# A change to a kernel

A Trainium2 kernel in raw Bass. Each change is traced through the code before it is run; then its result is given, and at the end why.

## The inputs

From the reference program:

~~~python
kernel_name = 'mk_conv_preact_d4_conv_nhwc192_r2_9f517b'
~~~

The reference program's inputs, by name, type and shape:

~~~text
x: float32 [4, 32, 32, 96]
L0_conv_in_proj_weight: float32 [384, 96]
L0_conv_out_proj_weight: float32 [96, 192]
L0_conv_x_proj_weight: float32 [4, 44, 192]
L0_conv_dt_projs_weight: float32 [4, 192, 12]
L0_conv_dt_projs_bias: float32 [4, 192]
L0_conv_A_logs: float32 [768, 16]
L0_conv_Ds: float32 [768]
L0_conv_out_norm_weight: float32 [192]
L0_conv_out_norm_bias: float32 [192]
L2_conv_in_proj_w: float32 [384, 96]
L2_conv_in_proj_b: float32 [384]
L2_conv_conv_w: float32 [192, 1, 3, 3]
L2_conv_conv_b: float32 [192]
L2_conv_x_proj_w: float32 [38, 192]
L2_conv_dt_proj_w: float32 [192, 6]
L2_conv_dt_proj_b: float32 [192]
L2_conv_A_log: float32 [192, 16]
L2_conv_Ds: float32 [192]
L2_conv_ln_g: float32 [192]
L2_conv_ln_b: float32 [192]
L2_conv_out_proj_w: float32 [96, 192]
L2_conv_out_proj_b: float32 [96]
L3_conv_in_proj_weight: float32 [384, 96]
L3_conv_out_proj_weight: float32 [96, 192]
L3_conv_x_proj_weight: float32 [4, 44, 192]
L3_conv_dt_projs_weight: float32 [4, 192, 12]
L3_conv_dt_projs_bias: float32 [4, 192]
L3_conv_A_logs: float32 [768, 16]
L3_conv_Ds: float32 [768]
L3_conv_out_norm_weight: float32 [192]
L3_conv_out_norm_bias: float32 [192]
~~~

## The kernel

This version passes the check below. Parts that the changes do not touch are left out, as marked.

~~~python
from contextlib import ExitStack, contextmanager
import concourse.bass as bass
from concourse import mybir
F32 = mybir.dt.float32
BF16 = mybir.dt.bfloat16
ALU = mybir.AluOpType
ACT = mybir.ActivationFunctionType
B, H, W, C = 4, 32, 32, 96
L = H * W
DI = 192
NS = 16
HALF = 512
BLK = 64
NBLK = DI // BLK
NP = NS // 2
# ... lines 16 to 27 left out
def group_norm(nc, name, x_cm, g_cm, group_mean):
    with cleared(nc) as (ctx, sems):
        def sb(n, shape):
            return ctx.enter_context(nc.sbuf_tensor(f"{name}_{n}", shape, F32))
# ... lines 32 to 88 left out
def motif_layer(nc, x_cm, g_cm, ident, cols):
    with cleared(nc) as (ctx, sems):
        def sb(n, shape=(128, W, C)):
            return ctx.enter_context(nc.sbuf_tensor(f"motif_{n}", list(shape), F32))
# ... lines 93 to 154 left out
        def _(dve):
# ... lines 156 to 201 left out
            def edge_sums(edge, view, own, right, diag, cross, base):
                for n, (pe_, po_) in enumerate(((right, own), (own, right), (diag, own), (own, diag), (cross, own))):
                    to = view(edge, n)
# ... lines 205 to 226 left out
TURN_TILES = 2 * NP * NBLK
GROUPS = 2 * NP
DECAYS, STATES, READS = 3, 3, 2
ACT_LAG, DVE_LAG = 4, 3
# ... lines 231 to 233 left out
PREPARE = [{("u", 0): (5, 6), ("u", 1): (8, 9), ("bc", 0): (10, 11), ("dt", 0): (22, 24), ("dt", 1): (30, 31),
            ("dt", 2): (32, 33), ("sum", 0): (34, 35), ("u", 2): (36, 37), ("sum", 1): (39, 40), ("sum", 2): (42, 43)},
           {("u", 0): (4, 5), ("u", 1): (7, 8), ("bc", 0): (10, 11), ("dt", 0): (14, 16), ("dt", 1): (18, 20),
            ("dt", 2): (22, 24), ("u", 2): (26, 27), ("sum", 0): (28, 29), ("sum", 1): (31, 32), ("sum", 2): (36, 37)}]
ACT_SOFTPLUS = [{("exp", 0): 28, ("log", 0): 29, ("one", 0): 30, ("less", 0): 31, ("relu", 0): 33, ("exp", 1): 36,
                 ("log", 1): 37, ("one", 1): 38, ("less", 1): 39, ("exp", 2): 39, ("log", 2): 40, ("relu", 1): 41,
                 ("one", 2): 41, ("less", 2): 42, ("relu", 2): 44},
# ... lines 241 to 248 stand in the diff
FILL, FILL_FIRST = 1, 8
FILL_AFTER = {(("z", 1), 1): 4, (("var", 0), 1): 0, (("out", 0), 0): 0, (("out", 0), 1): 0, (("sum", 2), 1): 0,
              (("sum", 1), 0): 0}
# ... lines 252 to 254 left out
    return sorted((t, key, i) for key, ts in table.items() for i, t in enumerate(ts))
HEAD_SIDES = side_uses(1, False)
TAIL_SIDES = [s for s in side_uses(0, True) if s[1] in FINISH]
class SideBank:
    def __init__(self):
        self.at = {(r, f): {(key, i): n for n, (_, key, i) in enumerate(side_uses(r, f))}
                   for r, f in ((0, False), (0, True), (1, False))}
        first, later, second = (len(self.at[k]) for k in ((0, False), (0, True), (1, False)))
        self.second, self.image = second, later + second
# ... lines 264 to 269 left out
def cross_scan_layer(nc, name, x_cm, g_cm, ident, cols_e, hbm, rank, eps):
    DIRS, NT = 2, TURN_TILES
    NJ = DIRS * NBLK // 2
    bank = SideBank()
    with cleared(nc) as (ctx, sems):
        def sb(n, shape, dt=F32):
            return ctx.enter_context(nc.sbuf_tensor(f"{name}_{n}", shape, dt))
# ... lines 277 to 308 left out
        sq_a, sq_b, gate_a, gate_b, y_a, y_b, more = (
            sb(n, [128, L]) for n in ("sq_a", "sq_b", "gate_a", "gate_b", "y_a", "y_b", "more"))
        e_of, l_of = (y_a, sq_a, gate_a), (y_b, sq_b, gate_b)
        delta = sb("delta", [128, NJ, L])
        du_01 = sb("du_01", [128, NJ - 1, L])
        du = [du_01[:, 0, :], du_01[:, 1, :], u[:, NJ - 1, :]]
        delta2 = sb("delta2", [128, DIRS * NBLK, L])
        du2 = sb("du2", [128, DIRS * NBLK, L])
        decay = sb("decay", [128, DECAYS - 1, L])
        state = sb("state", [128, STATES, L])
        read = sb("read", [128, READS, L])
        c_rows = sb("c_rows", [128, 2, L])
# ... lines 321 to 327 stand in the diff
         multiplied, y_added, bc_stored, y_free, y_out, rooted, silued, gated, x_added) = (
            sem(s) for s in (
                "weights", "cleared_w", "set_up", "consts", "side_ready", "side_free", "sp_abs", "sp_exp", "sp_log",
                "sp_one", "sp_less", "sp_gap", "sp_relu", "sp_du", "decay_ready",
                "scanned", "injected", "injected_c", "b_ready", "multiplied", "y_added", "bc_stored", "y_free", "y_out", "rooted",
                "silued", "gated", "x_added"))
        delta2_in = [sem(f"delta2_in{q}") for q in range(DIRS * NBLK)]
        du2_in = [sem(f"du2_in{q}") for q in range(DIRS * NBLK)]
        c_in = [sem(f"c_in{d}") for d in range(2)]
        b_in = [sem(f"b_in{d}") for d in range(2)]
        PER_BLOCK = 16 * 2
        MULT0, SCAN0, SUM0, INJECT0, READY0 = NBLK + 1, DECAYS, READS, 1, 2
        class Turn:
# ... lines 341 to 350 left out
            def use(self, key, i):
                return self.table[key, i] + self.base
        class Head:
            next, next_image, next_order, done_image, finish = 0, 0, 0, None, False
            sides = HEAD_SIDES
            def use(self, key, i):
                return [(k, h) for _, k, h in HEAD_SIDES].index((key, i))
        class Tail:
            done_image, finish = B - 1, True
            sides = TAIL_SIDES
            base = bank.base(B, 0, False)
            def use(self, key, i):
                return self.base + [(k, h) for _, k, h in TAIL_SIDES].index((key, i))
# ... lines 364 to 369 left out
        def wait_side(eng, n):
            eng.wait_ge(side_free, n + 2)
        block = ctx.enter_context(nc.Block())
        tiles = [(d, p, c) for d in range(DIRS) for p in range(NP) for c in range(NBLK)]
        n_setup = 4 + 1 + 2 + 4 + 4 + 2
        @block.sync
        def _(sp):
            sp.wait_ge(cleared_w, 1)
            for t, src in loads:
                sp.dma_start(t[tuple(slice(None) for _ in t.shape)], src).then_inc(weights, 16)
# ... lines 380 to 386 stand in the diff
                    sp.dma_start(du2[to, q, :], du[j][rows, :]).then_inc(du2_in[q], 16)
            def store_bc(turn):
                wait_side(sp, turn.use(("bc", 0), 1))
# ... lines 390 to 392 left out
            def load_b(G, order, g):
                d, p = g // NP, g % NP
                sp.wait_ge(b_ready, G + 1)
                sp.wait_ge(injected_c, G + 1)
# ... lines 397 to 441 left out
        def _(pe):
# ... lines 443 to 487 left out
            def keep_busy(bank, n):
                for _ in range(n):
                    nc.tensor.matmul(bank, ident[0:C, :], g_cm[:, 0:HALF], start=True, stop=True)
# ... lines 491 to 517 left out
            for _, key, i in HEAD_SIDES:
                side(Head(), key, i)
                keep_busy(y_ps[:, 2, :], FILL_AFTER.get((key, i), FILL))
            over_turns(pe, turn_of)
# ... lines 522 to 528 stand in the diff
            act.wait_ge(weights, 16 * len(loads))
            nc.scalar.activation(a_neg[:, :, :, :], a_neg[:, :, :, :], ACT.Exp).then_inc(consts, 1)
# ... lines 531 to 534 left out
            def take(turn, key, i):
                kind, j = key
                n, s = turn.use(key, i), slice(i * HALF, (i + 1) * HALF)
                act.wait_ge(side_ready, n + 1)
# ... lines 539 to 545 stand in the diff
                    ins = nc.scalar.copy(u[:, j, s], side_ps[:, :])
                elif kind == "bc":
                    ins = nc.scalar.copy(dbl[:, turn.next_order, s], side_ps[:, :])
                elif kind == "dt":
                    if not isinstance(turn, Head) and i == 0:
                        for q in range(2 * j, 2 * j + 2):
                            act.wait_ge(delta2_in[q], turn.next * PER_BLOCK)
                    bias = dt_bias[:, turn.next_order, j:j + 1]
# ... lines 554 to 559 stand in the diff
                elif kind == "cent":
                    if j == 1 and i == 0:
                        act.wait_ge(x_added, turn.done_image + 1)
                    act.wait_ge(gated, 4 * turn.done_image + 2 * j + i + 1)
                    to, r = ((sq_a, 128), (sq_b, BLK))[j]
                    ins = nc.scalar.activation(to[0:r, s], side_ps[0:r, :], ACT.Square)
                else:
                    ins = nc.scalar.activation(sq_a[:, s], side_ps[:, :], ACT.Ln, bias=eps_col[:, :])
                ins.then_inc(side_free, 1)
            def softplus(turn, kind, j):
                n = turn.next * NJ + j
                e, l = e_of[j], l_of[j]
                if kind == "exp":
                    act.wait_ge(sp_abs, 2 * n + 2)
                    nc.scalar.activation(e[:, :], e[:, :], ACT.Exp, scale=-1.0).then_inc(sp_exp, 1)
                elif kind == "log":
                    act.wait_ge(sp_exp, n + 1)
                    if j == 1 and turn.finish:
                        act.wait_ge(x_added, turn.done_image + 2)
                    nc.scalar.activation(l[:, :], e[:, :], ACT.Ln, bias=1.0).then_inc(sp_log, 1)
                elif kind == "one":
                    act.wait_ge(sp_exp, n + 1)
                    if j > 0 or not isinstance(turn, Head):
                        act.wait_ge(sp_gap, n)
                    nc.scalar.activation(more[:, :], e[:, :], ACT.Identity, bias=1.0).then_inc(sp_one, 1)
                elif kind == "less":
                    act.wait_ge(sp_one, n + 1)
                    nc.scalar.activation(more[:, :], more[:, :], ACT.Identity, bias=minus_col[:, :]).then_inc(sp_less, 1)
                else:
                    act.wait_ge(sp_gap, n + 1)
                    nc.scalar.activation(l[:, :], l[:, :], ACT.Relu).then_inc(sp_relu, 1)
# ... lines 591 to 595 left out
            def root(turn):
                wait_side(act, turn.use(("var", 0), 1))
                nc.scalar.activation(sq_a[:, :], sq_a[:, :], ACT.Exp, scale=-0.5).then_inc(rooted, 1)
            def take_y(image):
                act.wait_ge(y_added, (image + 1) * 2 * NT + SUM0)
                for i, s in halves():
                    for c, to in enumerate((y_a[0:BLK, s], y_a[BLK:128, s], y_b[0:BLK, s])):
                        nc.scalar.copy(to, y_ps[i * BLK:(i + 1) * BLK, c, :]).then_inc(y_out, 1)
                act.wait_ge(y_out, 6 * (image + 1))
                act.sem_inc(y_free, 1)
# ... lines 606 to 612 stand in the diff
                    if c == 1:
                        copy_b(number, number * GROUPS + p + NP * d, p + NP * d)
                    if p == 0:
                        act.wait_ge(delta2_in[d * NBLK + c], (number + 1) * PER_BLOCK)
# ... lines 617 to 624 stand in the diff
                        if at == t - ACT_LAG and key[0] in ACT_SIDES:
                            take(turn, key, i)
# ... lines 627 to 645 left out
            for _, key, i in TAIL_SIDES:
# ... lines 647 to 649 left out
                    silu(Tail())
                if (key, i) == (("var", 0), 1):
# ... lines 652 to 670 stand in the diff
                nc.gpsimd.tensor_tensor(xs, xs, sq_b[0:C, :], ALU.add).then_inc(x_added, 1)
            def inject_c(number, g):
                d, last = g // NP, NBLK - 1
                if g % NP == 0:
                    pool.wait_ge(du2_in[d * NBLK + last], (number + 1) * PER_BLOCK)
                pool.wait_ge(b_in[g % 2], (number * (GROUPS // 2) + g // 2 + 1) * 32)
                pool.wait_ge(multiplied, (number * GROUPS + g) * NBLK + MULT0)
                nc.gpsimd.tensor_tensor(state[:, last, :], du2[:, d * NBLK + last, :], b_rows[:, g % 2, :],
                                        ALU.mult).then_inc(injected_c, 1)
            def turn_of(turn):
                number = turn.number
                for t in range(NT):
# ... lines 683 to 685 left out
                    pool.wait_ge(scanned, number * NT + t + 1 + SCAN0)
                    if t % NBLK == 0:
                        pool.wait_ge(c_in[g % 2], (number * (GROUPS // 2) + g // 2 + 1) * 32)
                    pool.wait_ge(y_added, number * NT + t - READS + 1 + SUM0)
                    nc.gpsimd.tensor_tensor(read[:, t % READS, :], state[:, t % STATES, :], c_rows[:, g % 2, :],
# ... lines 691 to 700 stand in the diff
        def _(dve):
            for s, n in ((scanned, SCAN0), (multiplied, MULT0), (y_added, SUM0), (injected, INJECT0), (side_free, 1),
                         (y_free, 1), (x_added, 1), (b_ready, READY0), (injected_c, READY0)):
                for _ in range(n):
                    dve.sem_inc(s, 1)
            nc.vector.memset(w_dt[:, :, :], 0.0).then_inc(cleared_w, 1)
            n = [0]
            def setup(ins):
                n[0] += 1
                ins.then_inc(set_up, 1)
# ... lines 711 to 729 left out
            assert n[0] == n_setup, n[0]
            def finish_side(turn, key, i):
# ... lines 732 to 738 stand in the diff
                elif kind == "shift":
                    xs = x_cm[:, bass.ts(done, L)][:, s]
                    nc.vector.tensor_tensor(xs, xs, side_ps[0:C, :], ALU.add).then_inc(side_free, 1)
                else:
                    dve.wait_ge(rooted, done + 1)
                    nc.vector.tensor_tensor(sq_b[0:C, s], sq_a[0:C, s], side_ps[0:C, :], ALU.mult).then_inc(side_free, 1)
            def inject_tile(number, t):
                T, (d, p, c) = number * NT + t, tiles[t]
                g = t // NBLK
                if p == 0:
# ... lines 749 to 757 stand in the diff
                number = turn.number
# ... lines 759 to 776 stand in the diff
                    finish_side(Tail(), key, i)
CONV_TILES = NP * NBLK
CONV_FINISH = {("z", 0): (2, 2), ("z", 1): (3,), ("shift", 0): (12, 12), ("cent", 0): (13, 14), ("cent", 1): (15,),
               ("var", 0): (17, 18), ("out", 0): (19, 20)}
CONV_PREPARE = {("u", 0): (0, 0), ("u", 1): (1, 1), ("conv", 1): (5,), ("bc", 0): (8,), ("dt", 0): (9, 10),
                ("dt", 1): (11,), ("sum", 0): (16, 16), ("sum", 1): (17,)}
CONV_TAPS = {5: (0, 1), 6: (2, 3), 7: (4, 5), 8: (6, 7), 9: (8,)}
# ... lines 784 to 790 stand in the diff
        self.number = number
        self.done = number - 1 if number > 0 else None
        self.next = number + 1 if number + 1 < B else None
        tables = [t for t, use in ((CONV_FINISH, self.done is not None), (CONV_PREPARE, self.next is not None)) if use]
        self.sides = sorted((t, key, i) for table in tables for key, ts in table.items() for i, t in enumerate(ts))
        self.index = {(key, i): before + n for n, (_, key, i) in enumerate(self.sides)}
        self.end = before + len(self.sides)
    def use(self, key, i):
        return self.index[key, i]
def conv_scan_layer(nc, name, x_cm, g_cm, ident, hbm, rank, eps):
    NT, NJ, SLOTS = CONV_TILES, 2, NBLK + 1
    stages, end = [], 0
    for number in range(-1, B + 1):
        stages.append(Stage(number, end))
        end = stages[-1].end
    head, turns, tail = stages[0], stages[1:-1], stages[-1]
    with cleared(nc) as (ctx, sems):
        def sb(n, shape, dt=F32):
            return ctx.enter_context(nc.sbuf_tensor(f"{name}_{n}", shape, dt))
# ... lines 810 to 847 left out
        for i in range(2):
            to = slice(i * BLK, (i + 1) * BLK)
# ... lines 850 to 862 left out
        u, delta, du, e_of, l_of, gate, y = (pair(n) for n in ("u", "delta", "du", "e", "l", "gate", "y"))
        more = sb("more", [128, L])
        more_of = (more[:, :], more[:, 0:HALF])
# ... lines 866 to 868 left out
        du2 = sb("du2", [128, SLOTS, L])
        decay = sb("decay", [128, DECAYS - 1, L])
        state = sb("state", [128, STATES, L])
        read = sb("read", [128, READS, L])
        c_rows = sb("c_rows", [128, 2, L])
# ... lines 874 to 880 stand in the diff
         multiplied, y_added, bc_stored, y_free, y_out, rooted, silued, gated, x_added) = (
            sem(s) for s in (
                "weights", "cleared_w", "set_up", "consts", "side_ready", "side_free", "conved", "u_ready", "sp_abs",
                "sp_exp", "sp_log", "sp_one", "sp_less", "sp_gap", "sp_relu", "sp_du", "decay_ready",
                "scanned", "injected", "injected_c", "b_ready", "multiplied", "y_added", "bc_stored", "y_free", "y_out", "rooted",
                "silued", "gated", "x_added"))
        delta2_in = [sem(f"delta2_in{q}") for q in range(NBLK)]
        du2_in = [sem(f"du2_in{q}") for q in range(NBLK)]
        c_in = [sem(f"c_in{d}") for d in range(2)]
        b_in = [sem(f"b_in{d}") for d in range(2)]
        per_block = (16 * 2, 16 * 2, 16 * 4)
        MULT0, SCAN0, SUM0, INJECT0, READY0 = NBLK + 1, DECAYS, READS, 1, 2
        def wait_side(eng, n):
            eng.wait_ge(side_free, n + 2)
        def quarter(i):
            return slice(i * BLK, (i + 1) * BLK)
        def slot(image, q):
            return (image * NBLK + q) % SLOTS
# ... lines 899 to 902 left out
        def _(sp):
            sp.wait_ge(cleared_w, 3)
            for to, src in loads:
                sp.dma_start(to, src).then_inc(weights, 16)
            def copy_rows(dst, src, image, q, done):
                for side in range(2):
                    if q < 2:
                        sp.dma_start(dst[quarter(side), slot(image, q), :], src[0][quarter(q), :]).then_inc(done, 16)
                    else:
# ... lines 912 to 918 stand in the diff
                copy_rows(delta2, delta, image, q, delta2_in[q])
                if was >= 0 and last < 2:
                    sp.wait_ge(injected, (was * NP + NP - 1) * 2 + last + 1 + INJECT0)
                if was >= 0 and last == 2:
                    sp.wait_ge(injected_c, was * NP + NP + READY0)
                copy_rows(du2, du, image, q, du2_in[q])
            def store_bc(stage):
                wait_side(sp, stage.use(("bc", 0), 0))
                sp.dma_start(bc_dram[stage.next, :, :], dbl[0:2 * NS, :]).then_inc(bc_stored, 16)
            def load_b(image, g):
                G = image * NP + g
                sp.wait_ge(b_ready, G + 1)
                sp.wait_ge(injected_c, G + 1)
# ... lines 932 to 935 left out
            def load_c(image, g):
                G = image * NP + g
# ... lines 938 to 966 left out
        def _(pe):
# ... lines 968 to 1032 left out
            def keep_busy(bank, n):
                for _ in range(n):
                    nc.tensor.matmul(bank, ident[0:C, :], g_cm[:, 0:HALF], start=True, stop=True)
# ... lines 1036 to 1058 left out
                            nc.tensor.matmul(y_ps[quarter(i), k, :], lhs, rhs, start=False, stop=False,
                                             skip_group_check=True)
# ... lines 1061 to 1067 stand in the diff
            act.wait_ge(weights, 16 * len(loads))
            nc.scalar.activation(a_neg[:, :, :], a_neg[:, :, :], ACT.Exp).then_inc(consts, 1)
# ... lines 1070 to 1073 left out
            def take(stage, key, i):
# ... lines 1075 to 1077 left out
                if kind == "u":
                    to, r = ((padded_a, 128), (padded_b, BLK))[j]
                    if j == 0:
                        act.wait_ge(conved_s, stage.next * 9)
                    ins = nc.scalar.activation(to[0:r, 1 + i * H // 2:1 + (i + 1) * H // 2, 1:W + 1],
                                               side_ps[0:r, :].rearrange("p (h w) -> p h w", w=W), ACT.Identity,
                                               bias=in_bias[j][0:r, 0, j:j + 1])
                elif kind == "bc":
                    act.wait_ge(bc_stored, stage.next * 16)
                    nc.scalar.copy(dbl[:, 0:HALF], side_ps[0:BLK, :])
                    ins = nc.scalar.copy(dbl[:, HALF:L], side_ps[BLK:128, :])
                elif kind == "dt":
                    if i == 0:
                        for q in ((0, 1), (2,))[j]:
                            act.wait_ge(delta2_in[q], stage.next * per_block[q])
                    bias = dt_bias[j][:, j:j + 1]
# ... lines 1094 to 1099 stand in the diff
                                               bias=in_bias[j][:, 1, j:j + 1])
                elif kind == "cent":
                    if j == 1:
                        act.wait_ge(x_added, stage.done + 1)
                    act.wait_ge(gated, 3 * stage.done + 2 * j + i + 1)
                    to = (sq_a, sq_b)[j]
                    ins = nc.scalar.activation(to[:, s], side_ps[:, :], ACT.Square)
                else:
                    ins = nc.scalar.activation(sq_a[:, s], side_ps[:, :], ACT.Ln, bias=eps_col[:, :])
                ins.then_inc(side_free, 1)
            def softplus(stage, kind, j):
                n = stage.next * NJ + j
                e, l, m = e_of[j], l_of[j], more_of[j]
                if kind == "exp":
                    act.wait_ge(sp_abs, 3 * stage.next + 2 + j)
                    nc.scalar.activation(e[:, :], e[:, :], ACT.Exp, scale=-1.0).then_inc(sp_exp, 1)
                elif kind == "log":
                    act.wait_ge(sp_exp, n + 1)
                    nc.scalar.activation(l[:, :], e[:, :], ACT.Ln, bias=1.0).then_inc(sp_log, 1)
                elif kind == "one":
                    act.wait_ge(sp_exp, n + 1)
                    if n > 0:
                        act.wait_ge(sp_gap, n)
                    nc.scalar.activation(m, e[:, :], ACT.Identity, bias=1.0).then_inc(sp_one, 1)
                elif kind == "less":
                    act.wait_ge(sp_one, n + 1)
                    nc.scalar.activation(m, m, ACT.Identity, bias=minus_col[:, :]).then_inc(sp_less, 1)
                else:
                    act.wait_ge(sp_gap, n + 1)
                    nc.scalar.activation(l[:, :], l[:, :], ACT.Relu).then_inc(sp_relu, 1)
            def silu(stage):
                if stage.done is not None:
                    wait_side(act, stage.use(("z", 1), 0))
                    for g in gate:
                        nc.scalar.activation(g[:, :], g[:, :], ACT.Silu).then_inc(silued, 1)
# ... lines 1135 to 1141 stand in the diff
                    act.wait_ge(u_ready, stage.next * 2 + 2)
                    act.sem_inc(side_free, 1)
                act.preload_act_table_set("natural_log_exp_and_others")
            def root(stage):
                wait_side(act, stage.use(("var", 0), 1))
                nc.scalar.activation(sq_a[:, :], sq_a[:, :], ACT.Exp, scale=-0.5).then_inc(rooted, 1)
            def take_y(image):
                act.wait_ge(y_added, (image + 1) * NT + SUM0)
                for i, s in halves():
                    for c in range(2):
                        nc.scalar.copy(y[0][quarter(c), s], y_ps[quarter(i), c, :]).then_inc(y_out, 1)
                nc.scalar.copy(y[1][:, :], y_ps[:, 2, :]).then_inc(y_out, 1)
                act.wait_ge(y_out, 5 * (image + 1))
                act.sem_inc(y_free, 1)
            def copy_b(G):
# ... lines 1157 to 1163 stand in the diff
                if key == ("dt", 1) and stage is head:
                    for kind, j in (("exp", 0), ("log", 0), ("one", 0), ("less", 0), ("exp", 1), ("log", 1),
                                    ("relu", 0), ("one", 1), ("less", 1)):
                        softplus(stage, kind, j)
                if (key, i) == (("sum", 0), 1) and stage is head:
                    softplus(stage, "relu", 1)
# ... lines 1170 to 1173 left out
            for _, key, i in head.sides:
                if key[0] in CONV_ACT_SIDES:
                    take(head, key, i)
                    after(head, key, i)
            for turn in turns:
                number = turn.number
                for t, (p, c) in enumerate(tiles):
                    if c == 1:
                        copy_b(number * NP + p)
# ... lines 1183 to 1192 stand in the diff
                        if at == t - ACT_LAG and key[0] in CONV_ACT_SIDES:
                            take(turn, key, i)
                    if t == CONV_Y_AT and turn.done is not None:
# ... lines 1196 to 1200 left out
                    if turn.next is not None:
                        for kind, j in CONV_ACT.get(t, ()):
                            softplus(turn, kind, j)
            take_y(B - 1)
            for _, key, i in tail.sides:
                if key[0] in CONV_ACT_SIDES:
                    take(tail, key, i)
# ... lines 1208 to 1225 stand in the diff
                nc.gpsimd.tensor_tensor(xs, xs, sq_b[0:C, :], ALU.add).then_inc(x_added, 1)
            def inject_c(number, p):
                G, last = number * NP + p, NBLK - 1
                if p == 0:
                    pool.wait_ge(du2_in[last], (number + 1) * per_block[last])
                pool.wait_ge(b_in[G % 2], 32 * (G // 2 + 1))
# ... lines 1232 to 1239 stand in the diff
                    if c == 0:
                        inject_c(number, p)
                    pool.wait_ge(scanned, number * NT + t + 1 + SCAN0)
                    if c == 0:
                        pool.wait_ge(c_in[p % 2], (number * (NP // 2) + p // 2 + 1) * 32)
                    pool.wait_ge(y_added, number * NT + t - READS + 1 + SUM0)
                    nc.gpsimd.tensor_tensor(read[:, t % READS, :], state[:, t % STATES, :], c_rows[:, p % 2, :],
# ... lines 1247 to 1254 stand in the diff
            for s, n in ((scanned, SCAN0), (multiplied, MULT0), (y_added, SUM0), (injected, INJECT0), (side_free, 1),
                         (y_free, 1), (x_added, 1), (b_ready, READY0), (injected_c, READY0)):
                for _ in range(n):
                    dve.sem_inc(s, 1)
# ... lines 1259 to 1261 left out
            def setup(ins):
                n[0] += 1
                ins.then_inc(set_up, 1)
# ... lines 1265 to 1286 left out
            def tap(image, k):
                acc = conved[:, :].rearrange("p (h w) -> p h w", w=W)
                src, wk = padded_a[:, k // 3:k // 3 + H, k % 3:k % 3 + W], conv_w[:, 0, k:k + 1]
                if k == 0:
                    dve.wait_ge(u_ready, image * 2)
                    ins = nc.vector.tensor_scalar(acc, src, wk, None, ALU.mult)
                else:
                    dve.wait_ge(conved_s, image * 9 + k)
                    ins = nc.vector.scalar_tensor_tensor(out=acc, in0=src, scalar=wk, in1=acc, op0=ALU.mult, op1=ALU.add)
                ins.then_inc(conved_s, 1)
# ... lines 1297 to 1304 stand in the diff
                    nc.vector.scalar_tensor_tensor(out=xs, in0=side_ps[0:C, :], scalar=out_bias[:, 0:1], in1=xs,
                                                   op0=ALU.add, op1=ALU.add).then_inc(side_free, 1)
                else:
                    dve.wait_ge(rooted, stage.done + 1)
                    nc.vector.tensor_tensor(sq_b[0:C, s], sq_a[0:C, s], side_ps[0:C, :], ALU.mult).then_inc(side_free, 1)
            def inject_tile(number, t):
                T, (p, c) = number * NT + t, tiles[t]
                G = number * NP + p
                if p == 0:
# ... lines 1314 to 1328 stand in the diff
                    T = number * NT + t
                    if turn.next is not None:
                        if t in CONV_TAPS and 0 in CONV_TAPS[t]:
                            wait_side(dve, turn.use(("u", 0), 1))
# ... lines 1333 to 1344 stand in the diff
                    nc.vector.tensor_tensor_scan(state[:, c, :], by[:, :], fed[:, :], 0.0, ALU.mult,
                                                 ALU.add).then_inc(scanned, 1)
            for _, key, i in tail.sides:
                if key[0] in ("cent", "shift", "out"):
                    finish_side(tail, key, i)
def network(nc, hbm, out):
    with ExitStack() as ctx:
        def sb(n, shape):
            return ctx.enter_context(nc.sbuf_tensor(n, shape, F32))
# ... lines 1354 to 1435 left out
        a, _ = _ssm_arrays(np, n, g("in_proj_weight"), g("out_proj_weight"), g("x_proj_weight"),
                           g("dt_projs_weight"), g("dt_projs_bias"), g("A_logs"), g("Ds"), g("out_norm_weight"),
                           g("out_norm_bias"), 2, 2)
# ... lines 1439 to 1456 left out
~~~

## The check

Each version is built for the chip and then run in the instruction-level simulator with its race detector on. The run must end, and the outputs must be finite and agree with the reference within bounds. A version can fail by a data race, a semaphore race, a deadlock, NaN or inf, wrong values, a read of memory that it has not written, or a refusal by the build. The simulator fills memory that was never written with NaN and refuses most reads of bytes that still belong to an earlier tile.

## Change 1, to the kernel above

~~~diff
--- before.py
+++ after.py
@@ -241,8 +241,7 @@
                 {("exp", 0): 21, ("log", 0): 22, ("one", 0): 23, ("less", 0): 24, ("relu", 0): 26, ("exp", 1): 27,
                  ("log", 1): 28, ("one", 1): 29, ("less", 1): 30, ("relu", 1): 32, ("exp", 2): 33, ("log", 2): 34,
                  ("one", 2): 35, ("less", 2): 36, ("relu", 2): 38}]
-POOL_SOFTPLUS = [{29: ("gap", 0), 36: ("gap", 1), 37: ("du", 0), 39: ("gap", 2), 41: ("du", 1), 45: ("du", 2)},
-                 {22: ("gap", 0), 28: ("gap", 1), 32: ("du", 0), 34: ("gap", 2), 35: ("du", 1), 39: ("du", 2)}]
+POOL_GAP = [{29: 0, 36: 1, 39: 2}, {22: 0, 28: 1, 34: 2}]
 ACT_SIDES = ("u", "bc", "dt", "sum", "z", "cent", "var")
 SILU_AT, RSTD_AT, Y_AT, ADD_AT = 10, 29, 3, 33
 SKIP_AT = (1, 2, 3)
@@ -321,7 +320,8 @@
         b_rows = sb("b_rows", [128, 2, L])
         bc_dram = nc.dram_tensor(f"{name}_bc_dram", [2, DIRS, 2 * NS, L], F32, kind="Internal").ap()
         y_ps = ctx.enter_context(nc.psum_tensor(f"{name}_y_ps", [128, 3, HALF], F32))
-        b_ps = [ctx.enter_context(nc.psum_tensor(f"{name}_b_ps{i}", [128, L], F32)) for i in range(2)]
+        row_ps = ctx.enter_context(nc.psum_tensor(f"{name}_row_ps", [128, L], F32))
+        work_ps = ctx.enter_context(nc.psum_tensor(f"{name}_work_ps", [128, L], F32))
         side_ps = ctx.enter_context(nc.psum_tensor(f"{name}_side_ps", [128, HALF], F32))
         (weights, cleared_w, set_up, consts, side_ready, side_free, sp_abs, sp_exp, sp_log, sp_one,
          sp_less, sp_gap, sp_relu, sp_du, decay_ready, scanned, injected, injected_c, b_ready,
@@ -380,7 +380,7 @@
             def copy_block(n, q):
                 j, half = q // 2, q % 2
                 rows = slice(half * BLK, half * BLK + BLK)
-                sp.wait_ge(sp_du, n * NJ + j + 1)
+                sp.wait_ge(sp_du, 2 * (n * NJ + j) + 2)
                 for side in range(2):
                     to = slice(side * BLK, side * BLK + BLK)
                     sp.dma_start(delta2[to, q, :], delta[rows, j, :]).then_inc(delta2_in[q], 16)
@@ -522,7 +522,7 @@
             pe.wait_ge(scanned, B * 2 * NT + SCAN0)
             for _, key, i in TAIL_SIDES:
                 side(Tail(), key, i)
-                keep_busy(b_ps[0][:, 0:HALF], FILL_AFTER.get((key, i), FILL))
+                keep_busy(row_ps[:, 0:HALF], FILL_AFTER.get((key, i), FILL))
         @block.scalar
         def _(act):
             act.preload_act_table_set("natural_log_exp_and_others")
@@ -539,7 +539,7 @@
                 if kind == "u":
                     if not isinstance(turn, Head):
                         if j == 0:
-                            act.wait_ge(sp_du, turn.next * NJ)
+                            act.wait_ge(sp_du, turn.next * NJ * 2)
                         if j == 2:
                             for q in range(2 * j, 2 * j + 2):
                                 act.wait_ge(du2_in[q], turn.next * PER_BLOCK)
@@ -554,6 +554,7 @@
                     nc.scalar.activation(e_of[j][:, s], side_ps[:, :], ACT.Abs, bias=bias).then_inc(sp_abs, 1)
                     ins = nc.scalar.activation(delta[:, j, s], side_ps[:, :], ACT.Relu, bias=bias)
                 elif kind == "sum":
+                    act.wait_ge(sp_du, 2 * (turn.next * NJ + j) + i + 1)
                     ins = nc.scalar.copy(delta[:, j, s], side_ps[:, :])
                 elif kind == "z":
                     ins = nc.scalar.copy(gate_a[:, s] if j == 0 else gate_b[0:BLK, s], side_ps[0:(128, BLK)[j], :])
@@ -606,7 +607,7 @@
             def copy_b(number, G, g):
                 act.wait_ge(b_in[g % 2], (number * (GROUPS // 2) + g // 2 + 1) * 32)
                 act.wait_ge(scanned, (G - 1) * NBLK + 2 + SCAN0)
-                nc.scalar.copy(b_ps[g % 2][:, :], b_rows[:, g % 2, :]).then_inc(b_ready, 1)
+                nc.scalar.copy(row_ps[:, :], b_rows[:, g % 2, :]).then_inc(b_ready, 1)
             def turn_of(turn):
                 o, number = turn.r, turn.number
                 for t, (d, p, c) in enumerate(tiles):
@@ -617,8 +618,8 @@
                     act.wait_ge(scanned, number * NT + t - DECAYS + 1 + SCAN0)
                     g = t // NBLK
                     if c == 2:
-                        act.wait_ge(injected, (number * GROUPS + g) * 2 + 2 + INJECT0)
-                    to = b_ps[g % 2] if c == 2 else decay[:, c, :]
+                        act.wait_ge(scanned, number * NT + t - 1 + SCAN0)
+                    to = work_ps if c == 2 else decay[:, c, :]
                     nc.scalar.activation(to[:, :], delta2[:, d * NBLK + c, :], ACT.Exp,
                                          scale=a_neg[:, o * 2 + d, c, p:p + 1]).then_inc(decay_ready, 1)
                     for at, key, i in turn.sides:
@@ -652,19 +653,12 @@
                     root(Tail())
         @block.gpsimd
         def _(pool):
-            def softplus(turn, kind, j):
+            def gap(turn, j):
                 n = turn.next * NJ + j
-                if kind == "gap":
-                    pool.wait_ge(sp_log, n + 1)
-                    pool.wait_ge(sp_less, n + 1)
-                    l = l_of[j]
-                    nc.gpsimd.tensor_tensor(l[:, :], more[:, :], l[:, :], ALU.subtract).then_inc(sp_gap, 1)
-                else:
-                    wait_side(pool, turn.use(("sum", j), 1))
-                    if not isinstance(turn, Head):
-                        for q in range(2 * j, 2 * j + 2):
-                            pool.wait_ge(du2_in[q], turn.next * PER_BLOCK)
-                    nc.gpsimd.tensor_tensor(du[j], delta[:, j, :], u[:, j, :], ALU.mult).then_inc(sp_du, 1)
+                pool.wait_ge(sp_log, n + 1)
+                pool.wait_ge(sp_less, n + 1)
+                l = l_of[j]
+                nc.gpsimd.tensor_tensor(l[:, :], more[:, :], l[:, :], ALU.subtract).then_inc(sp_gap, 1)
             def add_x(turn):
                 wait_side(pool, turn.use(("out", 0), 1))
                 xs = x_cm[:, bass.ts(turn.done_image, L)]
@@ -691,10 +685,10 @@
                                             ALU.mult).then_inc(multiplied, 1)
                     if turn.finish and t == ADD_AT:
                         add_x(turn)
-                    if t in POOL_SOFTPLUS[turn.r]:
-                        softplus(turn, *POOL_SOFTPLUS[turn.r][t])
-            for kind, j in (("gap", 0), ("gap", 1), ("du", 0), ("gap", 2), ("du", 1), ("du", 2)):
-                softplus(Head(), kind, j)
+                    if t in POOL_GAP[turn.r]:
+                        gap(turn, POOL_GAP[turn.r][t])
+            for j in range(NJ):
+                gap(Head(), j)
             over_turns(pool, turn_of)
             add_x(Tail())
         @block.vector
@@ -732,7 +726,13 @@
                 kind, j = key
                 use, s = turn.use(key, i), slice(i * HALF, (i + 1) * HALF)
                 done = turn.done_image
+                if kind == "sum" and i == 0 and not isinstance(turn, Head):
+                    for q in range(2 * j, 2 * j + 2):
+                        dve.wait_ge(du2_in[q], turn.next * PER_BLOCK)
                 dve.wait_ge(side_ready, use + 1)
+                if kind == "sum":
+                    nc.vector.tensor_tensor(du[j][:, s], side_ps[:, :], u[:, j, s], ALU.mult).then_inc(sp_du, 1)
+                    return
                 if kind == "cent":
                     gate, r = ((gate_a, 128), (gate_b, BLK))[j]
                     nc.vector.tensor_tensor(gate[0:r, s], gate[0:r, s], side_ps[0:r, :], ALU.mult).then_inc(gated, 1)
@@ -749,9 +749,10 @@
                     dve.wait_ge(du2_in[d * NBLK + c], (number + 1) * PER_BLOCK)
                 if c == 0:
                     dve.wait_ge(b_ready, number * GROUPS + g + 1 + READY0)
-                to = b_ps[1 - g % 2]
-                dve.wait_ge(scanned, T + SCAN0)
-                nc.vector.tensor_tensor(to[:, :], du2[:, d * NBLK + c, :], b_ps[g % 2][:, :], ALU.mult).then_inc(injected, 1)
+                to = row_ps if c == 1 else work_ps
+                if c == 0:
+                    dve.wait_ge(scanned, T + SCAN0)
+                nc.vector.tensor_tensor(to[:, :], du2[:, d * NBLK + c, :], row_ps[:, :], ALU.mult).then_inc(injected, 1)
                 dve.wait_ge(injected, (number * GROUPS + g) * 2 + c + 1 + INJECT0)
                 return to
             def turn_of(turn):
@@ -759,18 +760,21 @@
                 for t, (d, p, c) in enumerate(tiles):
                     T, g = number * NT + t, t // NBLK
                     for at, key, i in turn.sides:
-                        if at == t - DVE_LAG and key[0] in ("cent", "shift", "out"):
+                        if at == t - DVE_LAG and key[0] in ("sum", "cent", "shift", "out"):
                             finish_side(turn, key, i)
                     if c < 2:
                         by, fed = decay[:, c, :], inject_tile(number, t)
                     else:
-                        by, fed = b_ps[g % 2], state[:, c, :]
+                        by, fed = work_ps, state[:, c, :]
                         dve.wait_ge(injected_c, number * GROUPS + g + 1 + READY0)
                     dve.wait_ge(decay_ready, T + 1)
                     dve.wait_ge(multiplied, T - STATES + 1 + MULT0)
                     way = slice(None, None, 1 if d == 0 else -1)
                     nc.vector.tensor_tensor_scan(state[:, c, way], by[:, way], fed[:, way], 0.0, ALU.mult,
                                                  ALU.add).then_inc(scanned, 1)
+            for _, key, i in HEAD_SIDES:
+                if key[0] == "sum":
+                    finish_side(Head(), key, i)
             over_turns(dve, turn_of)
             for _, key, i in TAIL_SIDES:
                 if key[0] in ("cent", "shift", "out"):
@@ -784,7 +788,7 @@
 CONV_ACT = {14: (("exp", 0),), 15: (("log", 0),), 16: (("one", 0), ("less", 0)), 17: (("exp", 1), ("log", 1)),
             18: (("one", 1), ("less", 1), ("relu", 0)), 19: (("relu", 1),)}
 CONV_ACT_SIDES = ("u", "bc", "dt", "sum", "z", "cent", "var")
-CONV_POOL = {14: ("gap", 0), 16: ("gap", 1), 18: ("du", 0), 19: ("du", 1)}
+CONV_GAP = {14: 0, 16: 1}
 CONV_SILU_AT, CONV_RSTD_AT, CONV_Y_AT, CONV_ADD_AT, CONV_STORE = 11, 22, 3, 23, 4
 class Stage:
     def __init__(self, number, before):
@@ -874,7 +878,8 @@
         b_rows = sb("b_rows", [128, 2, L])
         bc_dram = nc.dram_tensor(f"{name}_bc_dram", [B, 2 * NS, L], F32, kind="Internal").ap()
         y_ps = ctx.enter_context(nc.psum_tensor(f"{name}_y_ps", [128, 3, HALF], F32))
-        b_ps = [ctx.enter_context(nc.psum_tensor(f"{name}_b_ps{i}", [128, L], F32)) for i in range(2)]
+        row_ps = ctx.enter_context(nc.psum_tensor(f"{name}_row_ps", [128, L], F32))
+        work_ps = ctx.enter_context(nc.psum_tensor(f"{name}_work_ps", [128, L], F32))
         side_ps = ctx.enter_context(nc.psum_tensor(f"{name}_side_ps", [128, HALF], F32))
         (weights, cleared_w, set_up, consts, side_ready, side_free, conved_s, u_ready, sp_abs, sp_exp, sp_log, sp_one,
          sp_less, sp_gap, sp_relu, sp_du, decay_ready, scanned, injected, injected_c, b_ready,
@@ -912,7 +917,7 @@
                         for i, s in halves():
                             sp.dma_start(dst[quarter(side), slot(image, q), s], src[1][quarter(i), :]).then_inc(done, 16)
             def copy_block(image, q):
-                sp.wait_ge(sp_du, image * NJ + q // 2 + 1)
+                sp.wait_ge(sp_du, 3 * image + 2 + q // 2)
                 was, last = divmod(image * NBLK + q - SLOTS, NBLK)
                 if was >= 0:
                     sp.wait_ge(decay_ready, was * NT + NT - NBLK + last + 1)
@@ -1061,7 +1066,7 @@
             pe.wait_ge(scanned, B * NT + SCAN0)
             for _, key, i in tail.sides:
                 side(tail, key, i)
-                keep_busy(b_ps[0][:, 0:HALF], FILL_AFTER.get((key, i), FILL))
+                keep_busy(row_ps[:, 0:HALF], FILL_AFTER.get((key, i), FILL))
         @block.scalar
         def _(act):
             act.preload_act_table_set("natural_log_exp_and_others")
@@ -1094,6 +1099,7 @@
                     nc.scalar.activation(e_of[j][:, s], side_ps[:, :], ACT.Abs, bias=bias).then_inc(sp_abs, 1)
                     ins = nc.scalar.activation(delta[j][:, s], side_ps[:, :], ACT.Relu, bias=bias)
                 elif kind == "sum":
+                    act.wait_ge(sp_du, 3 * stage.next + 2 * j + i + 1)
                     ins = nc.scalar.copy(delta[j][:, s], side_ps[:, :])
                 elif kind == "z":
                     ins = nc.scalar.activation(gate[j][:, s], side_ps[:, :], ACT.Identity,
@@ -1135,7 +1141,7 @@
                 if stage.next is not None:
                     n = stage.use(("conv", 1), 0)
                     act.wait_ge(side_ready, n + 1)
-                    act.wait_ge(sp_du, stage.next * NJ)
+                    act.wait_ge(sp_du, stage.next * 3)
                     nc.scalar.activation(u[1][:, :], side_ps[:, :], ACT.Silu, bias=conv_b[1][:, 1:2]).then_inc(u_ready, 1)
                     act.wait_ge(conved_s, (stage.next + 1) * 9)
                     nc.scalar.activation(u[0][:, :], conved[:, :], ACT.Silu, bias=conv_b[0][:, 0:1]).then_inc(u_ready, 1)
@@ -1157,7 +1163,7 @@
                 act.wait_ge(b_in[G % 2], 32 * (G // 2 + 1))
                 if G > 0:
                     act.wait_ge(scanned, (G - 1) * NBLK + 2 + SCAN0)
-                nc.scalar.copy(b_ps[G % 2][:, :], b_rows[:, G % 2, :]).then_inc(b_ready, 1)
+                nc.scalar.copy(row_ps[:, :], b_rows[:, G % 2, :]).then_inc(b_ready, 1)
             def after(stage, key, i):
                 if key == ("u", 1) and i == 1 and stage is head:
                     silu(stage)
@@ -1183,10 +1189,9 @@
                     if p == 0:
                         act.wait_ge(delta2_in[c], (number + 1) * per_block[c])
                     act.wait_ge(scanned, number * NT + t - DECAYS + 1 + SCAN0)
-                    G = number * NP + p
                     if c == 2:
-                        act.wait_ge(injected, G * 2 + 2 + INJECT0)
-                    to = b_ps[G % 2] if c == 2 else decay[:, c, :]
+                        act.wait_ge(scanned, number * NT + t - 1 + SCAN0)
+                    to = work_ps if c == 2 else decay[:, c, :]
                     nc.scalar.activation(to[:, :], delta2[:, slot(number, c), :], ACT.Exp,
                                          scale=a_neg[:, c, p:p + 1]).then_inc(decay_ready, 1)
                     for at, key, i in turn.sides:
@@ -1208,18 +1213,12 @@
                     after(tail, key, i)
         @block.gpsimd
         def _(pool):
-            def softplus(stage, kind, j):
+            def gap(stage, j):
                 n = stage.next * NJ + j
-                if kind == "gap":
-                    pool.wait_ge(sp_log, n + 1)
-                    pool.wait_ge(sp_less, n + 1)
-                    l = l_of[j]
-                    nc.gpsimd.tensor_tensor(l[:, :], more_of[j], l[:, :], ALU.subtract).then_inc(sp_gap, 1)
-                else:
-                    wait_side(pool, stage.use(("sum", j), 1 - j))
-                    for q in ((0, 1), (2,))[j]:
-                        pool.wait_ge(du2_in[q], stage.next * per_block[q])
-                    nc.gpsimd.tensor_tensor(du[j][:, :], delta[j][:, :], u[j][:, :], ALU.mult).then_inc(sp_du, 1)
+                pool.wait_ge(sp_log, n + 1)
+                pool.wait_ge(sp_less, n + 1)
+                l = l_of[j]
+                nc.gpsimd.tensor_tensor(l[:, :], more_of[j], l[:, :], ALU.subtract).then_inc(sp_gap, 1)
             def add_x(stage):
                 wait_side(pool, stage.use(("out", 0), 1))
                 xs = x_cm[:, bass.ts(stage.done, L)]
@@ -1232,8 +1231,8 @@
                 pool.wait_ge(multiplied, G * NBLK + MULT0)
                 nc.gpsimd.tensor_tensor(state[:, last, :], du2[:, slot(number, last), :], b_rows[:, G % 2, :],
                                         ALU.mult).then_inc(injected_c, 1)
-            for kind, j in (("gap", 0), ("gap", 1), ("du", 0), ("du", 1)):
-                softplus(head, kind, j)
+            for j in range(NJ):
+                gap(head, j)
             for turn in turns:
                 number = turn.number
                 for t, (p, c) in enumerate(tiles):
@@ -1247,8 +1246,8 @@
                                             ALU.mult).then_inc(multiplied, 1)
                     if turn.done is not None and t == CONV_ADD_AT:
                         add_x(turn)
-                    if turn.next is not None and t in CONV_POOL:
-                        softplus(turn, *CONV_POOL[t])
+                    if turn.next is not None and t in CONV_GAP:
+                        gap(turn, CONV_GAP[t])
             add_x(tail)
         @block.vector
         def _(dve):
@@ -1297,8 +1296,14 @@
             def finish_side(stage, key, i):
                 kind, j = key
                 use, s = stage.use(key, i), slice(i * HALF, (i + 1) * HALF)
+                if kind == "sum" and i == 0:
+                    for q in ((0, 1), (2,))[j]:
+                        if stage.next > 0:
+                            dve.wait_ge(du2_in[q], stage.next * per_block[q])
                 dve.wait_ge(side_ready, use + 1)
-                if kind == "cent":
+                if kind == "sum":
+                    nc.vector.tensor_tensor(du[j][:, s], side_ps[:, :], u[j][:, s], ALU.mult).then_inc(sp_du, 1)
+                elif kind == "cent":
                     nc.vector.tensor_tensor(gate[j][:, s], gate[j][:, s], side_ps[:, :], ALU.mult).then_inc(gated, 1)
                 elif kind == "shift":
                     xs = x_cm[:, bass.ts(stage.done, L)][:, s]
@@ -1314,15 +1319,19 @@
                     dve.wait_ge(du2_in[c], (number + 1) * per_block[c])
                 if c == 0:
                     dve.wait_ge(b_ready, G + 1 + READY0)
-                to = b_ps[1 - G % 2]
-                dve.wait_ge(scanned, T + SCAN0)
-                nc.vector.tensor_tensor(to[:, :], du2[:, slot(number, c), :], b_ps[G % 2][:, :],
+                to = row_ps if c == 1 else work_ps
+                if c == 0:
+                    dve.wait_ge(scanned, T + SCAN0)
+                nc.vector.tensor_tensor(to[:, :], du2[:, slot(number, c), :], row_ps[:, :],
                                         ALU.mult).then_inc(injected, 1)
                 dve.wait_ge(injected, G * 2 + c + 1 + INJECT0)
                 return to
             wait_side(dve, head.use(("u", 0), 1))
             for k in range(9):
                 tap(0, k)
+            for _, key, i in head.sides:
+                if key[0] == "sum":
+                    finish_side(head, key, i)
             for turn in turns:
                 number = turn.number
                 for t, (p, c) in enumerate(tiles):
@@ -1333,12 +1342,12 @@
                         for k in CONV_TAPS.get(t, ()):
                             tap(turn.next, k)
                     for at, key, i in turn.sides:
-                        if at == t - DVE_LAG and key[0] in ("cent", "shift", "out"):
+                        if at == t - DVE_LAG and key[0] in ("sum", "cent", "shift", "out"):
                             finish_side(turn, key, i)
                     if c < 2:
                         by, fed = decay[:, c, :], inject_tile(number, t)
                     else:
-                        by, fed = b_ps[(number * NP + p) % 2], state[:, c, :]
+                        by, fed = work_ps, state[:, c, :]
                         dve.wait_ge(injected_c, number * NP + p + 1 + READY0)
                     dve.wait_ge(decay_ready, T + 1)
                     dve.wait_ge(multiplied, T - STATES + 1 + MULT0)
~~~

### Trace

1. The hunks in diff order.
 - `POOL_SOFTPLUS` becomes `POOL_GAP`: only the gap entries stay on Pool.
 - `b_ps[0..1]` become `row_ps` and `work_ps`, each `[128, 1024]` F32.
 - Cross `copy_block` waits for `sp_du` at `2*(n*NJ+j)+2`.
 - Tail `keep_busy` writes `row_ps[:, 0:HALF]`.
 - ACT "u" waits for `sp_du` at `next*NJ*2`. ACT "sum" gains a wait for `sp_du`.
 - `copy_b` writes `row_ps`. The c=2 decay writes `work_ps` after a `scanned` wait.
 - The Pool `softplus` loses its "du" arm, with its `wait_side` and `du2_in` waits.
 - DVE `finish_side` gains "sum": `du = side_ps * u`, incrementing `sp_du`.
 - `inject_tile` targets `work_ps` (c=0) or `row_ps` (c=1). The c=2 scan reads `work_ps`. DVE head and turn loops take the "sum" sides.
 - The conv layer gets the same set, with 3 increments of `sp_du` per image.

2. PSUM space. Each of the two tensors is 4 KiB per partition, as before. The total is `y_ps` 3 banks, `row_ps` 2, `work_ps` 2, `side_ps` 1, so 8 banks. It fits.

3. Can `copy_b` overwrite a row still in use? The wait is `scanned >= (G-1)*NBLK + 2 + SCAN0`. For G=1 this is 5, which means scans 0 and 1 are complete. `row_ps` of group 0 is read by injection 0, by injection 1 and by scan 1 as `fed`. Scan 1 is the last of them. For the last cross group of turn 0, G=15, the wait is 47, so scans up to 43 are done, and 43 is c=1 of group 14. The order holds.

4. Does the in-place injection at c=1 collide with injection 0? After the c=0 injection comes `dve.wait_ge(injected, (number * GROUPS + g) * 2 + c + 1 + INJECT0)`, value 2 in group 0 with one increment given at the start. Injection 1 therefore starts after injection 0 has finished. Source and destination patterns match exactly, with one PSUM input and one SBUF input, and the Trainium skill's PSUM page allows at most one tensor input from PSUM.

5. `work_ps` has three uses.
 - Injection at c=0 follows `scanned, T + SCAN0`, so scan T-1 (c=2) has ended.
 - The c=2 decay waits for `number*NT + t - 1 + SCAN0`. For t=2 this is 4, so scan 0 is complete, and scan 0 was the reader of injection 0. For t=47 it is 49, so scans up to 45 are complete.
 - The c=2 scan waits for `decay_ready, T + 1`.
 While ACT writes `work_ps` at c=2, DVE may be using `row_ps`, in other banks. No bank conflict arises here.

6. Tail filler: PE first waits for `scanned` at `B * 2 * NT + SCAN0` (conv: `B * NT + SCAN0`), so every reader of `row_ps` is done.

7. Is `u` written before the new DVE read? `side_ready` for "sum" comes from PE, and PE reuses `side_ps` after `side_free`, which ACT raised on its "u" copies. The PE body is left out; the single `side_ps` and `wait_side` convention indicate that chain. In the conv layer ACT increments `side_free` only after `u_ready` reaches its count. `u_ready` covers both halves.

8. Does the bank of `side_ps` see DVE and ACT together during "sum"? ACT waits for `2 * (turn.next * NJ + j) + i + 1`. For next=0, j=0, i=0 that is 1, raised when the DVE multiply completes. j=2, i=1 gives 6, the last increment of the turn. Conv: j=0 gives 1 and 2, and j=1 gives 3. The two reads are serial, and `side_free` follows the ACT copy.

9. Can the new DVE wait block the scans that ACT needs? The tightest place is conv `("sum", 0): (16, 16)`: DVE handles both halves at t=19, before scan 19. The second needs `side_free` for the first, which ACT gives at t=20. ACT at t=20 (c=2) needs `scanned` at 20-1+3=22, and scans 0 to 18 give 19+3=22. It passes with nothing to spare, and relu 0 was issued at t=18. In the cross layer sum 1 is used by DVE at t=42, after relu 1 on ACT at t=41, which needs scans only up to 39. No deadlock is seen.

10. The removed "du" block. Its waits were `wait_side(pool, turn.use(("sum", j), 1))` and `du2_in`. The second is re-created on DVE before each j. The first meant that ACT's copy into `delta[:, j, :]`, both halves, had completed before `du` ran, and hence before `sp_du` rose. What relied on it?

11. One reader is cross `copy_block`: `sp.wait_ge(sp_du, 2 * (n * NJ + j) + 2)`, followed by `sp.dma_start(delta2[to, q, :], delta[rows, j, :])`. For n=0, j=0, q=0 the wait is for 2. DVE raises `sp_du` to 2 on completing `du[0][:, 512:1024]`. ACT's `take` for ("sum", 0), i=1 waits for the very same value 2, and only then issues `nc.scalar.copy(delta[:, 0, 512:1024], side_ps)`.
 So value 2 releases both the DMA that reads `delta[0:64, 0, 0:1024]` and the ACT copy that writes columns 512 to 1023 of those partitions. The function has no `side_free` wait between. Even the i=0 copy is covered only through the PE reuse of `side_ps`.

12. Might an earlier SP instruction cover it? `store_bc` waits for the "bc" side, which precedes the "sum" sides. The caller lines are left out, so an additional wait there cannot be checked; every printed wait inside `copy_block` offers nothing for ACT's copy.
 ACT cannot have finished before value 2, since it starts on that value. The later `du2` DMAs are correctly covered, as `du` is what `sp_du` now counts.

13. The conv layer repeats it. `sp.wait_ge(sp_du, 3 * image + 2 + q // 2)` gives 2 for image 0, q=0, while ACT waits for 3*0+0+1+1=2 before `copy(delta[0][:, s], ...)`. For q=2 both wait for 3, and there ACT writes the whole of `delta[1]`. With `was < 0` at image 0, no further wait stands before `copy_rows(delta2, delta, ...)`. For the last image, 3, q=2 gives 12 on both sides.

14. What would be copied is the old relu part still in `delta`, or the sum, depending on timing. The values would be finite and possibly right if the ACT copy outruns the DMA, but nothing orders the two accesses.

15. Weighing: the row and work buffers, bank sharing and waits on the scan path close. The fault is that `sp_du` no longer implies that `delta` was written. It is present from the first block of either scan layer and independent of schedule as a missing order. With the race detector on, a data race between ACT's write and SP's DMA read of `delta` is forecast to be reported before any comparison of values. The residual doubt is an unseen wait in the callers.

Verdict before the run: it fails with a data race (chance of passing: 6 in 100).

### Result

The version failed with a data race.

~~~text
RaceCondition: Single-core race (core 0)
WRITE(L0_delta) without proper synchronization with prior op READ(L0_delta) that updates L0_delta2_in0 to 16, but this WRITE only waited on L0_delta2_in0 >= 0. The prior op is SDMA packets on HWDGE queue of SP (qSPDynamicHW) engines 0,1,2,3,4,5,6,7,8,9,10,11,12,13,14,15 (#23 on engine 0).
Prior Instruction I-196 :  SP DMACopy wait:S[L0_sp_du]>=2 out=[dt.float32@L0_delta2_set:[[6144, 64], [1, 1024]]] in=[dt.float32@L0_delta_set:[[3072, 64], [1, 1024]]] queue=qSPDynamicHW mode=Copy oob_is_err=True cce_op=AluOpType.bypass single_packet=False ant_dge_precooked=False  update:S[L0_delta2_in0]+=16
Current Instruction I-2636 : ACT TensorCopy wait:S[L0_sp_du]>=2 out=[dt.float32@L0_delta_set+512:[[3072, 128], [1, 512]]] in=[dt.float32@L0_side_ps_set:[[512, 128], [1, 512]]]  update:S[L0_side_free]++1
~~~

## Trying a fix

Steps 11 and 13 found this fault: I-196, the SP read of L0_delta, and I-2636, the ACT copy to L0_delta+512, both start on L0_sp_du>=2. A count of finished ACT copies must gate SP; `sum_out` supplies it in both layers, independently of side numbering.

~~~diff
--- before.py
+++ after.py
@@ -337,4 +337,5 @@
         b_in = [sem(f"b_in{d}") for d in range(2)]
         PER_BLOCK = 16 * 2
+        sum_out = sem("sum_out")
         MULT0, SCAN0, SUM0, INJECT0, READY0 = NBLK + 1, DECAYS, READS, 1, 2
         class Turn:
@@ -382,4 +383,5 @@
                 rows = slice(half * BLK, half * BLK + BLK)
                 sp.wait_ge(sp_du, 2 * (n * NJ + j) + 2)
+                sp.wait_ge(sum_out, 2 * (n * NJ + j) + 2)
                 for side in range(2):
                     to = slice(side * BLK, side * BLK + BLK)
@@ -556,5 +558,8 @@
                 elif kind == "sum":
                     act.wait_ge(sp_du, 2 * (turn.next * NJ + j) + i + 1)
-                    ins = nc.scalar.copy(delta[:, j, s], side_ps[:, :])
+                    nc.scalar.copy(delta[:, j, s], side_ps[:, :]).then_inc(sum_out, 1)
+                    act.wait_ge(sum_out, 2 * (turn.next * NJ + j) + i + 1)
+                    act.sem_inc(side_free, 1)
+                    return
                 elif kind == "z":
                     ins = nc.scalar.copy(gate_a[:, s] if j == 0 else gate_b[0:BLK, s], side_ps[0:(128, BLK)[j], :])
@@ -895,4 +900,5 @@
         b_in = [sem(f"b_in{d}") for d in range(2)]
         per_block = (16 * 2, 16 * 2, 16 * 4)
+        sum_out = sem("sum_out")
         MULT0, SCAN0, SUM0, INJECT0, READY0 = NBLK + 1, DECAYS, READS, 1, 2
         def wait_side(eng, n):
@@ -919,4 +925,5 @@
             def copy_block(image, q):
                 sp.wait_ge(sp_du, 3 * image + 2 + q // 2)
+                sp.wait_ge(sum_out, 3 * image + 2 + q // 2)
                 was, last = divmod(image * NBLK + q - SLOTS, NBLK)
                 if was >= 0:
@@ -1101,5 +1108,8 @@
                 elif kind == "sum":
                     act.wait_ge(sp_du, 3 * stage.next + 2 * j + i + 1)
-                    ins = nc.scalar.copy(delta[j][:, s], side_ps[:, :])
+                    nc.scalar.copy(delta[j][:, s], side_ps[:, :]).then_inc(sum_out, 1)
+                    act.wait_ge(sum_out, 3 * stage.next + 2 * j + i + 1)
+                    act.sem_inc(side_free, 1)
+                    return
                 elif kind == "z":
                     ins = nc.scalar.activation(gate[j][:, s], side_ps[:, :], ACT.Identity,
~~~

SP now reads `delta` only after the counted ACT copies complete: 2 per j in the cross layer, 2 then 1 in the conv layer. ACT waits for its own copy before raising `side_free`, so PE stays ordered and no new cross-engine cycle arises. The new risks are one more semaphore per layer and a second race hidden in the DVE path or left-out lines. The counts match, so a pass is likely. Chance of passing: 82 in 100.

The patched version passed the check.

The pass confirms that both layers run clean in the simulator; the patched version was not run on a chip. The patch cures the fault: SP's read of `delta` now follows every counted ACT copy, and `du` stays on DVE. It gives up ACT's freedom to run on past each "sum" copy, since ACT waits on `sum_out` before raising `side_free`. The conv hunks were not tested alone. SP's kept `sp_du` waits add no needed order.

## Why change 1 failed

The rule comes from the code: a wait must imply completion of the access it protects against. Before the change, Pool's `wait_side(pool, turn.use(("sum", j), 1))` supplied that, since `sp_du` rose only after it. The Trainium skill's overview page calls unsynchronised concurrent access to one memory a real hazard, so a chip could copy stale `delta` into `delta2` (not run).

The trace in hindsight. The forecast was right, and steps 10 to 12 decided it. The recounts agree: `copy_b` waits of 5 and 47, conv `scanned` value 22 at t=20, and 12 against 12 for conv image 3, q=2. Step 13's conv race was not reported in the failing version, since the run stopped at the report from the cross layer; the patched version orders it with `sum_out`. Step 7 inferred the PE chain from left-out lines. Step 12 left open a wait in the callers; the result settles that none ordered the pair. The patched version's pass supports the closings of steps 3 to 6, 8 and 9 in the simulator.

To carry over. When a semaphore's increment moves to another engine and drops a wait, list every waiter on it and check what else the old increment implied, here that ACT's copies into `delta` had finished before the DMA read it.
